# A change to a kernel

A Trainium2 kernel in raw Bass for eight cores. Each change is traced through the code before it is run; then its result is given, and at the end why.

## The inputs

From the reference program:

~~~python
kernel_name = 'mk_recurrent_d1_jaxref_r8_1e04d5'
~~~

The reference program's inputs, by name, type and shape, before any split over the cores:

~~~text
L0_attn_x: float32 [8, 256, 256]
L0_attn_W_qkv: float32 [8192, 256]
L0_attn_W_z: float32 [4096, 256]
L0_attn_W_b: float32 [32, 256]
L0_attn_W_a: float32 [32, 256]
L0_attn_conv_w: float32 [8192, 1, 4]
L0_attn_dt_bias: float32 [32]
L0_attn_A_log: float32 [32]
L0_attn_norm_w: float32 [128]
L0_attn_W_out: float32 [256, 4096]
L0_ffn_rw1: float32 [256, 128]
L0_ffn_rw2: float32 [128, 8]
L0_ffn_w1: float32 [8, 256, 1024]
L0_ffn_b1: float32 [8, 1024]
L0_ffn_w2: float32 [8, 1024, 256]
L0_ffn_b2: float32 [8, 256]
~~~

## The kernel

This version passes the check below. Parts that the changes do not touch are left out, as marked.

~~~python
from collections import namedtuple
from contextlib import ExitStack
import numpy as np
import concourse.bass as bass
from concourse import mybir
F32 = mybir.dt.float32
F16 = mybir.dt.float16
ALU = mybir.AluOpType
ACT = mybir.ActivationFunctionType
AX_X = mybir.AxisListType.X
P = 128
H = 256
KH = H // P
T = 256
NE = 8
# ... lines 16 to 21 stand in the diff
LAG = 4
LOPARTS = 4
HW = FW + OW
LOPART = HW // LOPARTS
RRING = 3
WRING = 8
PRE = 7
ERING = 3
URING = 3
EARLY = 3
SMALL = P + KH * 64 + KH * P + NE + NE + 1 + 1
ROUTE_EXP = 3
# ... lines 34 to 39 stand in the diff
    for m in range(2 * half, 2 * half + 2):
        out = S["raw_ps"][half][:, m % 2 * T:(m % 2 + 1) * T]
        for n, (w, x) in enumerate(((wh, xh), (wl, xh), (wh, xl))):
            for k in range(KH):
                last = nc.tensor.matmul(out, w[:, j % WRING, k * 768 + m * P:k * 768 + (m + 1) * P], x[:, k, :],
                                        start=(n == 0 and k == 0), stop=(n == 2 and k == KH - 1))
    return last
def tap_weight(S, j, m, tap):
    n = j * 16 + m * 4 + tap
    return S["cw"][:, n:n + 1]
def newest_tap(nc, S, j, half):
    for m in range(2 * half, 2 * half + 2):
        ins = nc.scalar.activation(S["cv"][:, m, :], S["raw_ps"][half][:, m % 2 * T:(m % 2 + 1) * T], ACT.Copy,
                                   scale=tap_weight(S, j, m, 3))
    return ins
def older_tap(nc, S, j, half, tap):
    old, cv = 3 - tap, S["cv"]
    for m in range(2 * half, 2 * half + 2):
        src = S["raw_ps"][half][:, m % 2 * T:(m % 2 + 1) * T - old]
        ins = nc.vector.scalar_tensor_tensor(cv[:, m, old:], src, tap_weight(S, j, m, tap), cv[:, m, old:],
                                             ALU.mult, ALU.add)
    return ins
def conv_silu(nc, S, half):
    return nc.scalar.activation(S["act4"][:, 2 * half:2 * half + 2, :], S["cv"][:, 2 * half:2 * half + 2, :], ACT.Silu)
def front_phase(nc, A, S, NB, NHK):
    NT = NB * 2
# ... lines 66 to 79 left out
    with ExitStack() as c:
        def sb(name, shape, dt=F32):
            return c.enter_context(nc.sbuf_tensor(name, shape, dt))
        def sem(name):
            return c.enter_context(nc.semaphore(name))
        def bank(name, shape):
            return c.enter_context(nc.psum_tensor(name, shape, F32))
        xs, xh, xl, accf, ident = S["xs"], S["xh"], S["xl"], S["accf"], S["ident"]
        raw = sb("expert_raw", [P, URING, W1])
        wh = sb("expert_hi", [P, 2 * ERING, W1], F16)
        wl = sb("expert_lo", [P, 2 * ERING, W1], F16)
# ... lines 91 to 103 left out
        xoh, xol = (sums[:, i * N:(i + 1) * N].bitcast(F16).rearrange("p (k n) -> p k n", k=KH) for i in range(2))
        h1 = sums[:, 2 * N:4 * N].rearrange("p (s n) -> p s n", s=2)
        consts = sb("small_inputs", [P, SMALL])
        part = dict(zip(("ident", "wab", "rw1", "rw2", "rank", "dtb", "alog"),
                        np.cumsum([0, P, KH * W2, KH * P, NE, NE, 1]).tolist()))
        cut = lambda n, w: consts[:, part[n]:part[n] + w]
        wab, rw1, rw2, rank = cut("wab", KH * W2), cut("rw1", KH * P), cut("rw2", NE), cut("rank", NE)
        dtb, alog = cut("dtb", 1)[0:32], cut("alog", 1)[0:32]
        wabh = sb("wabh", [P, KH * W2], F16)
        wabl = sb("wabl", [P, KH * W2], F16)
        rw1h = sb("rw1h", [P, KH * P], F16)
        rw1l = sb("rw1l", [P, KH * P], F16)
# ... lines 116 to 136 left out
        gh = sb("hidden_hi", [P, IC, N], F16)
        gl = sb("hidden_lo", [P, IC, N], F16)
        gb1 = sb("gelu_b1", [P, NE * IC])
        gb1s = sb("gelu_b1_hi_lo", [P, NE * IC, 2], F16)
# ... lines 141 to 145 left out
        pm = bank("misc_ps", [P, 512])
# ... lines 147 to 150 left out
        hid_ps = [bank(f"hid_ps{i}", [P, 2 * N]) for i in range(2)]
        out_ps = [bank(f"expert_ps{i}", [P, NT, H]) for i in range(2)]
        tail = bank("tail_ps", [P, 512])
# ... lines 154 to 201 left out
        s_id = sem("f16_constants")
# ... lines 203 to 215 left out
        def _(sp):
# ... lines 217 to 226 left out
            for n in ("nmask32", "cw", "nw", "b1"):
# ... lines 228 to 246 left out
        def _(pool):
            g = nc.gpsimd
            def lo(u, part):
                pool.wait_ge(s_hi, UPARTS * u + part + 1)
                cols = slice(part * W1PART, (part + 1) * W1PART)
                g.tensor_tensor(wl[:, u % (2 * ERING), cols], raw[:, u % URING, cols], wh[:, u % (2 * ERING), cols],
# ... lines 253 to 265 left out
            rstd_of(slice(0, NT), 0)
# ... lines 267 to 269 left out
            for n in range(NU):
                if n == 4:
                    rstd_of(slice(NT, NT + OEARLY), 1)
                if n == rest_slot + NREST:
                    rstd_of(slice(NT + OEARLY, NT + NTO), 2)
# ... lines 275 to 277 left out
        def _(act):
            a = nc.scalar
            def xT_hi(p):
# ... lines 281 to 284 left out
                a.copy(dst[:].rearrange("p k (t c) -> p t k c", t=NT), pt[:]).then_inc(s_xh, 1)
# ... lines 286 to 290 left out
            def hi(u, part):
# ... lines 292 to 298 left out
                cols = slice(part * W1PART, (part + 1) * W1PART)
                a.copy(wh[:, u % (2 * ERING), cols], raw[:, u % URING, cols]).then_inc(s_hi, 1)
# ... lines 301 to 306 left out
            a.copy(ab[:], pp[0:W2, 0]).then_inc(s_abc, 1)
            router_hidden(0)
            act.wait_ge(s_c2, 64)
            for n in range(NU):
# ... lines 311 to 319 left out
                a.copy(gh[:, n % IC], g32[n % GRING][:]).then_inc(s_gh, 1)
                if n == 0:
                    a.activation(gb1[:], S["b1"][:], ACT.Gelu).then_inc(s_gb, 1)
                if n == 2:
                    act.wait_ge(s_gb, 1)
                    a.copy(gb1s[:, :, 0], gb1[:]).then_inc(s_gb, 1)
# ... lines 326 to 350 left out
            a.copy(gateT.rearrange("e s n -> e (s n)"), hid_ps[0][0:NE, :]).then_inc(s_gcc, 1)
            act.wait_ge(s_cgr, 1)
            a.copy(biasr, hid_ps[1][0:NE, 0:H]).then_inc(s_cgc, 1)
# ... lines 354 to 359 left out
        def _(dve):
            v = nc.vector
            n_r, n_v = [0], [0]
            def chain(ins, s, n):
                n[0] += 1
                ins.then_inc(s, 1)
                dve.wait_ge(s, n[0])
            def decay(ins):
                chain(ins, s_v, n_v)
            def route(ins):
                chain(ins, s_r, n_r)
            def ln_stats(src, tiles, t0):
                for t in tiles:
                    last = v.bn_stats(stats[:, t0 + t, :], src[:, t, :])
# ... lines 374 to 379 left out
            def normed(dst, src, t):
                return v.tensor_scalar(dst, src, mv[:, t, 0:1], rstd[:, t:t + 1], ALU.subtract, ALU.mult)
            def xT_lo(p):
                dve.wait_ge(s_xh, p + 1)
                src, dst = (xh, xl) if p == 0 else (xoh, xol)
# ... lines 385 to 387 left out
                v.tensor_tensor(pairs(dst), pt[:], pairs(src), ALU.subtract).then_inc(s_xl, 1)
            def probabilities(r, k):
# ... lines 390 to 392 left out
                route(v.tensor_tensor(r.t0[:], r.lg[:], r.red[:].unsqueeze(2).to_broadcast(wide), ALU.subtract))
            def choose(r, m, w):
                wide = [P, r.tiles, NE]
                route(v.tensor_reduce(w[:], r.pr[:], AX_X, ALU.max))
                route(v.tensor_tensor(m[:], r.pr[:], w[:].unsqueeze(2).to_broadcast(wide), ALU.is_equal))
                route(v.tensor_tensor(m[:], m[:], rank.unsqueeze(1).to_broadcast(wide), ALU.mult))
                route(v.tensor_reduce(r.red[:], m[:], AX_X, ALU.max))
                route(v.tensor_tensor(m[:], m[:], r.red[:].unsqueeze(2).to_broadcast(wide), ALU.is_equal))
            def softmax(r, k):
# ... lines 402 to 405 left out
                route(v.tensor_tensor(r.pr[:], r.t0[:], r.red[:].unsqueeze(2).to_broadcast(wide), ALU.mult))
            def second(r):
                route(v.scalar_tensor_tensor(r.pr[:], r.m0[:], -4.0, r.pr[:], ALU.mult, ALU.add))
# ... lines 409 to 421 left out
            v.tensor_copy(ident[:], cut("ident", P)).then_inc(s_sw, 1)
# ... lines 423 to 426 left out
            def beta():
                dve.wait_ge(s_a, 2)
                decay(v.tensor_scalar(nega[:], expa[:], -1.0, None, ALU.mult))
# ... lines 430 to 432 left out
            def decays_to_rows():
# ... lines 434 to 440 left out
                decay(v.tensor_tensor_scan(gb[0:32, :], dcut[:], zrow, 0.0, ALU.mult, ALU.add))
            def head_hi(h, part):
                dve.wait_ge(S["s_wld"][h % RRING], 16 * (h // RRING + 1))
                cols = slice(part * LOPART, (part + 1) * LOPART)
                v.tensor_copy(S["wh"][:, h % WRING, cols], S["wraw"][:, h % RRING, cols]).then_inc(s_hh, 1)
            def head_lo(h, part):
# ... lines 447 to 449 left out
                cols = slice(part * LOPART, (part + 1) * LOPART)
                v.tensor_tensor(S["wl"][:, h % WRING, cols], S["wraw"][:, h % RRING, cols], S["wh"][:, h % WRING, cols],
# ... lines 452 to 457 left out
            def add(e):
# ... lines 459 to 461 left out
                for t in range(NT):
                    last = v.scalar_tensor_tensor(accf[:, t, :], out_ps[e % 2][:, t, :], S["gate"][:, t, e:e + 1],
                                                  accf[:, t, :], ALU.mult, ALU.add)
                last.then_inc(s_acc, 1)
            wide_own = [P, NT, NE]
            spread = lambda w: w[:].unsqueeze(2).to_broadcast(wide_own)
            for n in range(NU):
# ... lines 469 to 487 left out
                if n == 8:
                    route(v.tensor_tensor(own.m0[:], own.m0[:], spread(own.w0), ALU.mult))
                    route(v.tensor_tensor(own.m1[:], own.m1[:], spread(own.w1), ALU.mult))
                    route(v.tensor_tensor(S["gate"][:], own.m0[:], own.m1[:], ALU.add))
                if rest_slot <= n < rest_slot + NREST:
                    k = OEARLY + 2 * (n - rest_slot)
                    last = ln_stats(xo, range(k, k + 2), NT)
                    if n == rest_slot + NREST - 1:
                        last.then_inc(s_st, 1)
                if n == rest_slot + NREST:
                    ln_mean_var(range(OEARLY, NTO), NT, 2)
                if n == 11:
# ... lines 500 to 505 stand in the diff
                if n and head_part(n - 1):
                    head_lo(*head_part(n - 1))
                if n + 2 in pair_slot:
                    p = pair_slot[n + 2]
                    dve.wait_ge(s_rstd, 2 if 2 * p <= OEARLY else 3)
                    for t in range(2 * p, 2 * p + 2):
                        last = normed(xo[:, t - NT, :], xo[:, t - NT, :], t)
                    last.then_inc(s_xn, 1)
                if n in pair_slot:
                    xT_lo(pair_slot[n])
                if n >= PLAG and (n - PLAG) % IC == IC - 1:
# ... lines 517 to 539 left out
                if n == route_slot + 12:
                    dve.wait_ge(s_cnt, 1)
                    route(v.tensor_scalar(actv[:], pct, 0.0, None, ALU.is_gt))
                    act0 = actv[:, 0:NE].unsqueeze(1).to_broadcast(wide_own)
                    act1 = actv[:, NE:2 * NE].unsqueeze(1).to_broadcast(wide_own)
                    route(v.tensor_tensor(a0[:], act0, spread(own.w0), ALU.mult))
                    route(v.tensor_tensor(a1[:], act1, spread(own.w1), ALU.mult))
# ... lines 547 to 555 left out
            decay(v.tensor_scalar(S["ngin"][:], S["col"][:, :, 0:32], -1.0, None, ALU.mult))
# ... lines 557 to 561 left out
        def _(pe):
            mm = nc.tensor.matmul
            def transposes(p):
# ... lines 565 to 567 left out
                for t in range(NT):
                    src = xn[:, t] if p == 0 else xo[:, NT * (p - 1) + t]
                    for k in range(KH):
                        last = nc.tensor.transpose(pt[:, t, k, :], src[:, k * P:(k + 1) * P], ident[:])
                last.then_inc(s_tr, 1)
            def project(out, ws, width, p):
                hi, lo = (xh, xl) if p == 0 else (xoh, xol)
                for n, (w, x) in enumerate(((ws[0], hi), (ws[1], hi), (ws[0], lo))):
                    for k in range(KH):
                        last = mm(out, w[:, k * width:(k + 1) * width], x[:, k, :],
# ... lines 578 to 586 left out
            def logits(p):
# ... lines 588 to 590 left out
                for t in range(NT):
                    out = plg[0][:, t] if p == 0 else plg[1][:, NT * (p - 1) + t]
                    last = mm(out, h1[:, p % 2, t * P:(t + 1) * P], rw2, start=True, stop=True)
                last.then_inc(s_lg, 1)
            def hidden(n):
# ... lines 596 to 601 left out
                for m, (w, x) in enumerate(((wh, xh), (wl, xh), (wh, xl))):
                    for kk in range(KH):
                        last = mm(hid_ps[n % 2][:, 0:N], w[:, half, kk * I + k * P:kk * I + (k + 1) * P], x[:, kk, :],
                                  start=(m == 0 and kk == 0), stop=(m == 2 and kk == KH - 1))
                last.then_inc(s_hid, 1)
            def product(n):
# ... lines 608 to 614 left out
                for t in range(NT):
                    for m, (x, w) in enumerate(((gh, wh), (gh, wl), (gl, wh))):
                        last = mm(out_ps[e % 2][:, t, :], x[:, k, t * P:(t + 1) * P], w[:, half, k * H:(k + 1) * H],
                                  start=(k == 0 and m == 0 and t == 0), stop=(k == IC - 1 and m == 2),
                                  skip_group_check=True)
                last.then_inc(s_out, 1)
            def bias_only(e):
# ... lines 622 to 624 left out
                for h in range(KH):
                    for k in range(IC):
                        cols = slice(k * H + h * P, k * H + (h + 1) * P)
                        mm(cg[:, e, h, :], wh[:, half, cols], gb1s[:, e * IC + k, :], start=(k == 0), stop=False,
                           skip_group_check=True)
                        last = mm(cg[:, e, h, 0:1], wl[:, half, cols], gb1s[:, e * IC + k, 0:1], start=False,
                                  stop=(k == IC - 1), skip_group_check=True)
# ... lines 632 to 638 left out
            for n in range(NU + PLAG):
# ... lines 640 to 659 left out
                if n == route_slot + 11:
                    pe.wait_ge(s_r, GATE_STEPS + ROUTE_STEPS)
                    pe.wait_ge(s_cst, 6)
                    mm(pct, ones[:], own.cnt[:], start=True, stop=False)
                    mm(pct, ones[:], oth.cnt[:], start=False, stop=True).then_inc(s_cnt, 1)
            pe.wait_ge(s_gc, 1)
            pe.wait_ge(s_g32, NU)
            for s, w in enumerate((a0, a1)):
                for t in range(NT):
                    last = nc.tensor.transpose(hid_ps[0][0:NE, s * N + t * P:s * N + (t + 1) * P], w[:, t, :], ident[:])
            last.then_inc(s_gcT, 1)
            pe.wait_ge(s_cgT, 1)
            for h in range(KH):
                last = nc.tensor.transpose(hid_ps[1][0:NE, h * P:(h + 1) * P], biasT[:, h, :], ident[:])
# ... lines 674 to 678 left out
            for t in range(NT):
                tok = slice(t * P, (t + 1) * P)
                mm(out_ps[0][:, t, :], gateT[:, 0, tok], b2r, start=True, stop=False)
                last = mm(out_ps[0][:, t, :], gateT[:, 1, tok], biasr, start=False, stop=True)
            last.then_inc(s_to, 1)
            pe.wait_ge(s_v, 9)
            for t in range(NT):
                last = nc.tensor.transpose(pgt[:, t, :], gb[:, t * P:(t + 1) * P], ident[0:W2, 0:W2])
            last.then_inc(s_gt, 1)
def attention_phase(nc, A, S, NB, NHK):
    NT = NB * 2
    NJ = NB * NHK
    ident, id16 = S["ident"], S["id16"]
    xh, xl, acca, accf, xs = S["xh"], S["xl"], S["acca"], S["accf"], S["xs"]
    with ExitStack() as c:
        def sb(name, shape, dt=F32):
            return c.enter_context(nc.sbuf_tensor(name, shape, dt))
        def ring(name, shape, dt=F32):
            return [sb(f"{name}{i}", shape, dt) for i in range(RING)]
        def sem(name):
            return c.enter_context(nc.semaphore(name))
# ... lines 700 to 707 left out
        qkT = ring("qkT", [P, 2, 2, 2, P], F16)
        vtok = ring("v_tok", [P, 2, 2, P])
        sz = ring("silu_z", [P, 2, 2, P])
        dbc = ring("decay_rows", [P, 2, T])
        Ib = sb("identity_beta", [P, 4, P])
        Eb = sb("E_strict_beta", [P, 4, P])
        E1b = sb("E_incl_beta", [P, 4, P])
        kw = sb("k_weighted", [P, 2, P])
        kwh = ring("k_weighted_hi", [P, 2, P], F16)
        kwl = ring("k_weighted_lo", [P, 2, P], F16)
        A32 = sb("A32", [P, 4, P])
        M32 = sb("M32", [P, 4, P])
        Ah = ring("A_hi", [P, 4, P], F16)
# ... lines 721 to 728 stand in the diff
        Dh = [sb(f"D_hi{i}", [P, 2, P], F16) for i in range(2)]
        rh = sb("residual", [P, 2, P], F16)
        Dl = [sb(f"D_lo{i}", [P, 2, P], F16) for i in range(2)]
        Sh = sb("S_hi", [P, 2, P], F16)
        Sl = sb("S_lo", [P, 2, P], F16)
        QS = sb("q_state", [P, 2, P])
        o1 = sb("o_chunk1", [P, 2, P])
        y = ring("y", [P, 2, 2, P])
        ysq = sb("y_sq", [P, 4, P])
        ysum = sb("y_sq_sum", [P, 4])
        yme = sb("y_mean_sq_eps", [P, 4])
        yr = sb("y_rms", [P, 4])
        yn = sb("y_unit", [P, 4, P])
# ... lines 742 to 749 stand in the diff
        raw_z = shared[3]
        tok_qk, tok_v = units(shared[1]), units(shared[3])
        chan_qk = units(shared[2])
        sims = shared[0][:].rearrange("p (c x t) -> p c x t", c=2, x=2)
        outs = [units(shared[0])[:, 0:2], units(shared[3])[:, 0:2]]
        chan_y = units(shared[0])
        prod = shared[0]
        s_dbc = [c.enter_context(nc.semaphore(f"decay_rows_loaded{i}")) for i in range(RING)]
        s_ssum = c.enter_context(nc.semaphore("ssq_summed"))
# ... lines 759 to 764 stand in the diff
        s_kws = sem("k_weighted")
        s_kwt = sem("k_weighted32")
        s_kw = sem("k_weighted_lo_ready")
        s_Al = sem("A_lo_ready")
        s_Ml = sem("M_lo_ready")
        s_yr = sem("y_rms_ready")
        s_yn = sem("y_unit_ready")
        s_raw = S["s_raw"]
        s_z = sem("z_in_psum")
        s_tqk = sem("qk_tok_in_psum")
        s_tv = sem("v_tok_in_psum")
        s_T = sem("qkT_in_psum")
        s_kk = sem("kk_qk_in_psum")
        s_P = [sem(f"inv_P_in_psum{i}") for i in range(2)]
# ... lines 779 to 781 left out
        s_dd = [sem(f"correction_in_psum{i}") for i in range(2)]
# ... lines 783 to 795 left out
        s_X = [sem(f"inv_X_copied{i}") for i in range(2)]
# ... lines 797 to 811 left out
        s_M = sem("M_ready")
        s_nP = [sem(f"neg_P_ready{i}") for i in range(2)]
        s_r = [sem(f"residual_ready{i}") for i in range(2)]
        s_Sl = sem("S_lo_ready")
        s_R1 = sem("R1_ready")
        s_o1 = sem("o_chunk1_ready")
        s_y = [sem("y_ready0"), sem("y_ready1")]
        s_yss = sem("y_ss_ready")
        s_yl = sem("yT_lo_ready")
        s_acc = sem("out_added")
        s_fin = sem("final_step")
        def side(q, a):
# ... lines 824 to 831 stand in the diff
            eng.wait_ge(s, n + 1)
        def spare(eng, s, n, slots=1):
            if n >= slots:
                eng.wait_ge(s, n + 1 - slots)
        def take(x, uses):
            for back, readers in uses:
                if 0 <= x.j - back < NJ:
                    for s in readers:
                        ready(nc.tensor, s, x.j - back)
                    return
        def take_level(x, uses):
            for back, level, ch in uses:
                if 0 <= x.j - back < NJ:
                    ready(nc.tensor, s_nP[ch], (x.j - back) * NLEV + level)
                    return
        def drive(step):
            for s in range(NJ + LAG):
                def at_lag(lag, stage, *args):
                    if 0 <= s - lag < NJ:
                        stage(Step(s - lag, (s - lag) % RING), *args)
# ... lines 852 to 854 left out
        def _(sp):
            def load(x):
                spare(sp, s_E1b, x.j, RING)
                sp.dma_start(dbc[x.p][:], A["dscr"][2 * x.j:2 * x.j + 2, :]
                             .partition_broadcast(P)).then_inc(s_dbc[x.p], 16)
                h = x.j + RRING
                if PRE <= h < NHK:
                    sp.wait_ge(s_wlo, LOPARTS * (h - RRING + 1))
                    sp.dma_start(wraw[:, h % RRING], A["wattn"][h]).then_inc(s_wld[h % RRING], 16)
            def step(at_lag):
                at_lag(0, load)
            sp.wait_ge(S["s_dst"], 16)
            drive(step)
            sp.wait_ge(s_fin, 1)
            sp.dma_start(A["out"].rearrange("(n p) h -> p n h", p=P), xs[:, 0:NT, :]).then_inc(s_done, 16)
            sp.wait_ge(s_done, 16)
# ... lines 871 to 876 stand in the diff
                    if h >= WRING:
                        ready(pool, s_out, h - WRING)
                    g.dma_start(wh[:, h % WRING], A["wattn"][h]).then_inc(s_whd[h % RRING], 16)
            def head_lo(x, part):
                h = x.j + 2
                if PRE <= h < NHK:
                    if part == 0:
                        pool.wait_ge(s_wld[h % RRING], 16 * (h // RRING + 1))
                        pool.wait_ge(s_whd[h % RRING], 16 * ((h - PRE) // RRING + 1))
                    cols = slice(part * LOPART, (part + 1) * LOPART)
                    g.tensor_tensor(wl[:, h % WRING, cols], wraw[:, h % RRING, cols], wh[:, h % WRING, cols],
                                    ALU.subtract).then_inc(s_wlo, 1)
            def entering(x):
                spare(pool, s_E1b, x.j)
                spare(pool, s_Eb, x.j)
                for ch in range(2):
                    b = S["col"][:].rearrange("p n w -> p (n w)")[:, ch * 64 + 32 + 2 * x.j:ch * 64 + 34 + 2 * x.j]
                    ins = g.tensor_tensor(four(Ib)[:, :, ch], ident[:].unsqueeze(1).to_broadcast([P, 2, P]),
                                          b.unsqueeze(2).to_broadcast([P, 2, P]), ALU.mult)
                ins.then_inc(s_Ib, 1)
# ... lines 897 to 900 left out
            def unit(x):
                ready(pool, s_ssq, x.j)
                spare(pool, s_qkn, x.j)
                g.tensor_tensor(rn[:], ssq[:], S["half"][:], ALU.pow).then_inc(s_rn, 1)
            def weigh_k(x):
# ... lines 906 to 908 left out
                spare(pool, s_S, x.j, RING)
                wend = E1b[:].rearrange("p (v c) t -> p v c t", v=2)[:, :, 0, P - 1:P].to_broadcast([P, 2, P])
                k0 = qkn[:, 0:1, :].to_broadcast([P, 2, P])
                g.tensor_tensor(kw[:], k0, wend, ALU.mult).then_inc(s_kwt, 1)
                g.tensor_tensor(kwh[x.p][:], k0, wend, ALU.mult).then_inc(s_kws, 1)
# ... lines 914 to 917 left out
            def A_lo(x):
                ready(pool, s_Ah, x.j)
                spare(pool, s_rs[1], x.j, RING)
                g.tensor_tensor(Al[x.p][:], A32[:], Ah[x.p][:], ALU.subtract).then_inc(s_Al, 1)
            def M_lo(x):
                ready(pool, s_Mh, x.j)
                spare(pool, s_o[1], x.j, RING)
                g.tensor_tensor(Ml[x.p][:], M32[:], Mh[x.p][:], ALU.subtract).then_inc(s_Ml, 1)
            def gated_1(x):
                ready(pool, s_o1, x.j)
                ready(pool, s_sz, x.j)
                spare(pool, s_ysq, x.j, RING)
                spare(pool, s_yn, x.j, RING)
                g.tensor_tensor(y[x.p][:, 1], o1[:], sz[x.p][:, 1], ALU.mult).then_inc(s_y[1], 1)
# ... lines 932 to 935 left out
            def y_unit(x):
                ready(pool, s_yr, x.j)
                spare(pool, s_yT, x.j)
                g.tensor_tensor(yn[:], y[x.p][:].rearrange("p c v t -> p (c v) t"),
                                yr[:].unsqueeze(2).to_broadcast([P, 4, P]), ALU.mult).then_inc(s_yn, 1)
            def step(at_lag):
# ... lines 942 to 944 left out
                at_lag(0, unit)
# ... lines 946 to 958 left out
        def _(act):
# ... lines 960 to 967 left out
            def silu_z(x):
                ready(act, s_z, x.j)
                spare(act, s_y[0], x.j, RING)
                spare(act, s_y[1], x.j, RING)
# ... lines 972 to 982 left out
            def v_tok(x):
                ready(act, s_tv, x.j)
                spare(act, s_R1, x.j, RING)
                spare(act, s_r[0], x.j, RING)
                a.copy(vtok[x.p][:].rearrange("p v c t -> p (v c) t"), tok_v).then_inc(s_vt, 1)
            def qk_hi(x):
                ready(act, s_T, x.j)
                spare(act, s_KQ, x.j, RING)
                spare(act, s_kk, x.j, RING)
                a.copy(side(qkT[x.p], 0), chan_qk).then_inc(s_qkh, 1)
            def A_hi(x):
                ready(act, s_A, x.j)
                spare(act, s_rs[1], x.j, RING)
                a.copy(Ah[x.p][:], A32[:]).then_inc(s_Ah, 1)
            def M_hi(x):
                ready(act, s_M, x.j)
                spare(act, s_o[1], x.j, RING)
                a.copy(Mh[x.p][:], M32[:]).then_inc(s_Mh, 1)
            def grow(x, k, ch):
# ... lines 1002 to 1011 stand in the diff
                    spare(act, s_d[1], x.j)
                    a.copy(Rh[:], vtok[x.p][:, :, 0, :]).then_inc(s_Rh[0], 1)
                else:
                    ready(act, s_R1, x.j)
                    a.copy(Rh[:], R1[:]).then_inc(s_Rh[1], 1)
            def D_hi(x, ch):
                ready(act, s_d[ch], x.j)
                spare(act, s_o[ch], x.j)
                if ch == 0:
                    spare(act, s_S, x.j)
                a.copy(Dh[ch][:], b_s[:, 0:2, :]).then_inc(s_Dh[ch], 1)
            def D_lo(x, ch):
                ready(act, s_dd[ch], x.j)
                a.copy(Dl[ch][:], b_s[:, 0:2, :]).then_inc(s_Dl[ch], 1)
            def S_hi(x):
                ready(act, s_S, x.j)
                spare(act, s_KQ, x.j)
                a.copy(Sh[:], b_s[:, 0:2, :]).then_inc(s_Sh, 1)
# ... lines 1030 to 1035 left out
            def y_square(x):
# ... lines 1037 to 1039 left out
                for n in range(4):
                    ins = a.activation(ysq[:, n, :], y[x.p][:, n // 2, n % 2, :], ACT.Square, accum_out=ysum[:, n:n + 1])
                ins.then_inc(s_ysq, 1)
# ... lines 1043 to 1046 left out
            def step(at_lag):
                at_lag(2, silu, 1)
                at_lag(3, grow, 5, 0)
                at_lag(4, y_square)
                at_lag(3, grow, 5, 1)
                at_lag(2, A_hi)
                at_lag(3, grow, 6, 0)
                at_lag(0, newest, 0)
                at_lag(3, D_hi, 0)
                at_lag(3, grow, 6, 1)
                at_lag(2, grow, 0, 0)
                at_lag(2, M_hi)
                at_lag(2, grow, 0, 1)
                at_lag(2, v_tok)
                at_lag(3, D_lo, 0)
                at_lag(2, grow, 1, 0)
                at_lag(4, y_hi)
                at_lag(3, S_hi)
                at_lag(2, grow, 1, 1)
                at_lag(1, newest, 1)
                at_lag(2, grow, 2, 0)
                at_lag(0, silu, 0)
                at_lag(2, grow, 2, 1)
                at_lag(3, right_side, 1)
                at_lag(3, q_state)
                at_lag(2, grow, 3, 0)
                at_lag(3, D_hi, 1)
                at_lag(1, silu_z)
                at_lag(2, grow, 3, 1)
                at_lag(1, qk_hi)
                at_lag(2, grow, 4, 0)
# ... lines 1078 to 1080 left out
                at_lag(2, grow, 4, 1)
            drive(step)
        @block.vector
        def _(dve):
# ... lines 1085 to 1097 left out
            def unit(x):
                ready(dve, s_rn, x.j)
                spare(dve, s_T, x.j)
                spare(dve, s_kws, x.j)
                v.tensor_tensor(qkn[:], tok_qk, rn[:].unsqueeze(2).to_broadcast([P, 4, P]), ALU.mult).then_inc(s_qkn, 1)
            def qk_T(x):
                ready(dve, s_qkh, x.j)
                v.tensor_tensor(side(qkT[x.p], 1), chan_qk, side(qkT[x.p], 0), ALU.subtract).then_inc(s_qkT, 1)
            def decays(x):
# ... lines 1107 to 1110 left out
                dve.wait_ge(s_dbc[x.p], 16 * (x.j // RING + 1))
                v.tensor_tensor_scan(E1b[:].rearrange("p u t -> p (u t)"), dbc[x.p][:].rearrange("p v t -> p (v t)"),
                                     Ib[:].rearrange("p u t -> p (u t)"), 0.0, ALU.mult, ALU.add).then_inc(s_E1b, 1)
            def matrix_A(x):
                ready(dve, s_kk, x.j)
                ready(dve, s_Eb, x.j)
                spare(dve, s_Ah, x.j)
                spare(dve, s_Al, x.j)
                for w in range(2):
                    ins = v.tensor_tensor(four(A32)[:, w], sims[:, :, 0, :], four(Eb)[:, w], ALU.mult)
                ins.then_inc(s_A, 1)
            def matrix_M(x):
                ready(dve, s_kk, x.j)
                ready(dve, s_E1b, x.j)
                spare(dve, s_Mh, x.j)
                spare(dve, s_Ml, x.j)
                for w in range(2):
                    ins = v.tensor_tensor(four(M32)[:, w], sims[:, :, 1, :], four(E1b)[:, w], ALU.mult)
# ... lines 1129 to 1143 stand in the diff
                                ALU.subtract).then_inc(s_r[ch], 1)
            def S_lo(x):
                ready(dve, s_Sh, x.j)
                v.tensor_tensor(Sl[:], b_s[:, 0:2, :], Sh[:], ALU.subtract).then_inc(s_Sl, 1)
            def right_side_1(x):
                ready(dve, s_KQ, x.j)
                for w in range(2):
                    ins = v.scalar_tensor_tensor(R1[:, w, :], b_s[:, w, :], since_start("ngin", x, 32, w), vtok[x.p][:, w, 1, :],
                                                 ALU.mult, ALU.add)
                ins.then_inc(s_R1, 1)
            def gated_0(x):
                ready(dve, s_o[0], x.j)
                ready(dve, s_sz, x.j)
                spare(dve, s_ysq, x.j, RING)
                spare(dve, s_yn, x.j, RING)
                v.tensor_tensor(y[x.p][:, 0], outs[0], sz[x.p][:, 0], ALU.mult).then_inc(s_y[0], 1)
# ... lines 1160 to 1164 left out
            def y_norm(x):
                ready(dve, s_ysq, x.j)
                spare(dve, s_yr, x.j)
                v.tensor_scalar(yme[:], ysum[:], 1.0 / P, 1e-6, ALU.mult, ALU.add).then_inc(s_yss, 1)
            def y_lo(x):
                ready(dve, s_yh, x.j)
                v.scalar_tensor_tensor(yT[:, 1], chan_y, S["nw"][:, 0:1], yT[:, 0], ALU.mult, ALU.subtract).then_inc(s_yl, 1)
            def add(x):
# ... lines 1173 to 1176 left out
                else:
                    dve.wait_ge(s_mul, 2)
                    v.tensor_tensor(dst, prod[:], gate, ALU.mult).then_inc(s_acc, 1)
            def branches(x):
                if x.j == NJ - 2:
                    ready(dve, s_acc, x.j)
                    dve.wait_ge(s_sg, 1)
                    v.tensor_tensor(acca[:], acca[:], accf[:], ALU.mult).then_inc(s_mul, 1)
                    dve.wait_ge(s_mul, 1)
                    v.tensor_tensor(xs[:, 0:NT], xs[:, 0:NT], acca[:], ALU.add).then_inc(s_mul, 1)
            def step(at_lag):
# ... lines 1188 to 1195 left out
                at_lag(1, unit)
# ... lines 1197 to 1228 left out
        def _(pe):
            mm = nc.tensor.matmul
# ... lines 1231 to 1242 left out
            def project_z(x):
# ... lines 1244 to 1246 left out
                for t in range(2):
                    for n, (w, xn) in enumerate(((wh, xh), (wl, xh), (wh, xl))):
                        for k in range(KH):
                            last = mm(raw_z[:, t * H:(t + 1) * H], xn[:, k, t * P:(t + 1) * P], w[:, slot, k * 768 + 512:(k + 1) * 768],
                                      start=(n == 0 and k == 0), stop=(n == 2 and k == KH - 1))
                last.then_inc(s_z, 1)
            def qk_to_tokens(x):
                take(x, [(1, (s_cv[1],))])
                ready(pe, s_silu[0], x.j)
                for n, (m, ch) in enumerate(((1, 0), (1, 1), (0, 0), (0, 1))):
                    last = nc.tensor.transpose(tok_qk[:, n, :], act4[:, m, ch * P:(ch + 1) * P], ident[:])
                last.then_inc(s_tqk, 1)
            def v_to_tokens(x):
                take(x, [(2, (s_o1,)), (0, (s_sz,))])
                ready(pe, s_silu[1], x.j)
                for w in range(2):
                    for ch in range(2):
                        last = nc.tensor.transpose(tok_v[:, 2 * w + ch, :], act4[:, 2 + w, ch * P:(ch + 1) * P], ident[:])
                last.then_inc(s_tv, 1)
            def to_channels(x):
                take(x, [(-1, (s_cv[0],)), (1, (s_qkT,))])
                ready(pe, s_qkn, x.j)
                for ch in range(2):
                    for n in range(2):
                        last = nc.tensor.transpose(chan_qk[:, ch * 2 + n, :], qkn[:, 2 * n + ch, :], ident[:])
                last.then_inc(s_T, 1)
            def similarities(x):
                take(x, [(2, (s_y[0],)), (3, (s_acc,)), (3, (s_yl,)), (1, (s_A, s_M,))])
                ready(pe, s_qkT, x.j)
                for ch in range(2):
                    for n, (a, b) in enumerate(((0, 0), (0, 1), (1, 0))):
                        last = mm(sims[:, ch].rearrange("p x t -> p (x t)"), qkT[x.p][:, a, ch, 0, :],
                                  qkT[x.p][:, b, ch].rearrange("p x t -> p (x t)"), start=(n == 0), stop=(n == 2))
                last.then_inc(s_kk, 1)
            def unit(ch, w):
                return 2 * w + ch
            P_bank_before = [
             {1: [(1, 6, 1)],
              2: [(0, 1, 1)],
              3: [(0, 2, 1)],
              4: [(0, 3, 1)],
              5: [(0, 4, 1)],
              6: [(0, 5, 1)]},
             {1: [(0, 1, 0)],
              2: [(0, 2, 0)],
              3: [(0, 3, 0)],
              4: [(0, 4, 0)],
              5: [(0, 5, 0)],
              6: [(0, 6, 0)]}]
# ... lines 1296 to 1330 stand in the diff
                    ready(pe, s_QS, x.j)
                for w in range(2):
                    last = mm(b_s[:, w, :], XF[x.p][:, 2 * ch + w, :], Rh[:, w, :], start=True, stop=True)
                last.then_inc(s_d[ch], 1)
            def residual(x, ch):
                ready(pe, s_Dh[ch], x.j)
                ready(pe, s_Al, x.j)
                for w in range(2):
                    for m, lhs in enumerate((id16[:, 0:P], Ah[x.p][:, unit(ch, w), :], Al[x.p][:, unit(ch, w), :])):
                        last = mm(b_s[:, w, :], lhs, Dh[ch][:, w, :], start=(m == 0), stop=(m == 2))
                last.then_inc(s_rs[ch], 1)
            def correct(x, ch):
                ready(pe, s_r[ch], x.j)
                for w in range(2):
                    last = mm(b_s[:, w, :], XF[x.p][:, 2 * ch + w, :], rh[:, w, :], start=True, stop=True)
                last.then_inc(s_dd[ch], 1)
            def outputs(x, ch):
# ... lines 1348 to 1353 left out
                for w in range(2):
                    for m, (a, d) in enumerate(((Mh, Dh), (Ml, Dh), (Mh, Dl))):
                        last = mm(outs[ch][:, w, :], a[x.p][:, unit(ch, w), :], d[ch][:, w, :], start=(m == 0), stop=(m == 2))
                last.then_inc(s_o[ch], 1)
            def state(x):
                ready(pe, s_Dl[0], x.j)
                ready(pe, s_kw, x.j)
                for w in range(2):
                    for m, (a, d) in enumerate(((kwh, Dh), (kwl, Dh), (kwh, Dl))):
                        last = mm(b_s[:, w, :], a[x.p][:, w, :], d[0][:, w, :], start=(m == 0), stop=(m == 2))
                last.then_inc(s_S, 1)
            def on_state(x):
                ready(pe, s_Sl, x.j)
                for n in range(2):
                    for m, (a, d) in enumerate(((0, Sh), (0, Sl), (1, Sh))):
                        last = mm(b_s[:, 2 * n:2 * n + 2, :].rearrange("p v t -> p (v t)"), qkT[x.p][:, a, 1, n, :],
                                  d[:].rearrange("p v t -> p (v t)"), start=(m == 0), stop=(m == 2))
                last.then_inc(s_KQ, 1)
            def y_T(x):
                take(x, [(-2, (s_A, s_M,)), (0, (s_y[0],))])
                ready(pe, s_yn, x.j)
                for w in range(4):
                    last = nc.tensor.transpose(chan_y[:, w, :], yn[:, w, :], ident[:])
                last.then_inc(s_yT, 1)
            def out(x):
# ... lines 1379 to 1381 left out
                for ch in range(2):
                    for w in range(2):
                        for m, (a, wt) in enumerate(((0, wh), (0, wl), (1, wh))):
                            last = mm(prod[:, ch * H:(ch + 1) * H], yT[:, a, 2 * ch + w, :], wt[:, slot, FW + w * H:FW + (w + 1) * H],
# ... lines 1386 to 1434 left out
def build(nc, A, NB, NHK):
    NT, N = NB * 2, NB * T
    with ExitStack() as c:
        def sb(name, shape, dt=F32):
            return c.enter_context(nc.sbuf_tensor(name, shape, dt))
        def sem(name):
            return c.enter_context(nc.semaphore(name))
        S = {
            "xs": sb("x_tok", [P, NT, H]),
            "xh": sb("xT_hi", [P, KH, N], F16),
            "xl": sb("xT_lo", [P, KH, N], F16),
            "accf": sb("ffn_sum", [P, NT, H]),
# ... lines 1447 to 1454 stand in the diff
            "half": sb("minus_half", [P, 4]),
            "col": sb("gin_beta_cols", [P, NT, 64]),
            "ngin": sb("neg_gin_cols", [P, NT, 32]),
            "gate": sb("gate", [P, NT, NE]),
            "dcut": sb("decay_rows_cut", [32, N]),
        }
        S["wraw"] = sb("w_raw", [P, RRING, HW])
        S["wh"] = sb("w_hi", [P, WRING, HW], F16)
        S["wl"] = sb("w_lo", [P, WRING, HW], F16)
        S["s_wld"] = [sem(f"head_loaded{i}") for i in range(RRING)]
        S["s_whd"] = [sem(f"head_hi_loaded{i}") for i in range(RRING)]
        S["s_wlo"] = sem("head_lo_split")
        S["raw_ps"] = [c.enter_context(nc.psum_tensor(n, [P, 512], F32)) for n in ("qk_ps", "v_ps")]
# ... lines 1468 to 1472 left out
        S["s_t1"] = [sem(f"conv_tap1{i}") for i in range(2)]
        S["s_t2"] = [sem(f"conv_tap2{i}") for i in range(2)]
        S["s_t3"] = [sem(f"newest_tap{i}") for i in range(2)]
        S["s_raw"] = [sem(f"qk_v_raw_in_psum{i}") for i in range(2)]
        front_phase(nc, A, S, NB, NHK)
        attention_phase(nc, A, S, NB, NHK)
def shape_constants():
    t = np.arange(P)
    ident = np.eye(P, dtype=np.float32)
    masks = np.zeros((P, NLEV, P), np.float32)
    for k in range(NLEV):
# ... lines 1484 to 1491 stand in the diff
    import numpy as np
    import concourse.bacc as bacc
    from concourse.bass_utils import run_bass_kernel_spmd
    g = lambda a: np.asarray(a)
    x = g(L0_attn_x)
    NB = x.shape[0] // CORES
    wqkv, wz, wout = g(L0_attn_W_qkv), g(L0_attn_W_z), g(L0_attn_W_out)
    NHK = wz.shape[0] // 256
    K = NHK * P
    q, k, v = wqkv[:K].reshape(NHK, P, H), wqkv[K:2 * K].reshape(NHK, P, H), wqkv[2 * K:].reshape(NHK, 2 * P, H)
    front = np.concatenate([q, k, v, wz.reshape(NHK, 2 * P, H)], axis=1)
    front = front.reshape(NHK, 768, KH, P).transpose(0, 3, 2, 1).reshape(NHK, P, FW)
    outw = wout.T.reshape(NHK, 2, P, H).transpose(0, 2, 1, 3).reshape(NHK, P, OW)
    wattn = np.concatenate([front, outw], axis=2)
    cw = g(L0_attn_conv_w)[:, 0, :]
    cw = np.stack([cw[:K].reshape(NHK, P, 4), cw[K:2 * K].reshape(NHK, P, 4),
                   cw[2 * K:].reshape(NHK, 2, P, 4)[:, 0], cw[2 * K:].reshape(NHK, 2, P, 4)[:, 1]], axis=1)
    cw = cw.transpose(2, 0, 1, 3).reshape(P, NHK * 16)
    def col32(a):
        out = np.zeros((P, 1), np.float32)
        out[:a.shape[0], 0] = a
        return out
    def rows32(w):
        out = np.zeros((32, H), np.float32)
        out[:w.shape[0]] = w
        return out
    wab = np.concatenate([rows32(g(L0_attn_W_a)), rows32(g(L0_attn_W_b))], axis=0).reshape(64, KH, P).transpose(2, 1, 0)
    w1 = g(L0_ffn_w1).reshape(NE, KH, P, I).transpose(0, 2, 1, 3).reshape(NE, P, KH * I)
    w2 = g(L0_ffn_w2).reshape(NE, IC, P, H).transpose(0, 2, 1, 3).reshape(NE, P, IC * H)
    ident, masks, rank = shape_constants()
    arrays = {
        "wattn": wattn,
        "wffn": np.concatenate([w1, w2], axis=2),
        "cw": cw,
        "small": np.concatenate([ident, wab.reshape(P, -1),
                                 g(L0_ffn_rw1).reshape(KH, P, P).transpose(1, 0, 2).reshape(P, KH * P), g(L0_ffn_rw2),
                                 rank, col32(g(L0_attn_dt_bias)), col32(g(L0_attn_A_log))], axis=1),
        "nmask32": masks,
# ... lines 1530 to 1533 left out
    arrays = {f"in_{n}": np.ascontiguousarray(a) for n, a in arrays.items()}
    per_core = [{**arrays, "in_x": np.ascontiguousarray(np.roll(x, -c * NB, axis=0).reshape(-1, H))}
# ... lines 1536 to 1543 left out
    return np.concatenate([r.results[c]["out"].reshape(NB, T, H) for c in range(CORES)], axis=0)
~~~

## The check

Each version is built for the chip and then run in the instruction-level simulator with its race detector on. The run must end, and the outputs must be finite and agree with the reference within bounds. A version can fail by a data race, a semaphore race, a deadlock, NaN or inf, wrong values, a read of memory that it has not written, or a refusal by the build. The simulator fills memory that was never written with NaN and refuses most reads of bytes that still belong to an earlier tile.

## Change 1, to the kernel above

~~~diff
--- before.py
+++ after.py
@@ -16,6 +16,7 @@
 I = 1024
 IC = I // P
 NLEV = 7
+HB = P // 2
 FW = KH * 768
 OW = 2 * H
 RING = 3
@@ -34,6 +35,8 @@
 ROUTE_STEPS = ROUTE_EXP + 16
 GATE_STEPS = ROUTE_STEPS + 3
 CORES = 8
+HALVES = (slice(0, HB), slice(HB, P))
+TOP, BOTTOM = HALVES
 Step = namedtuple("Step", "j p")
 def raw_product(nc, S, j, half):
     wh, wl, xh, xl = S["wh"], S["wl"], S["xh"], S["xl"]
@@ -500,6 +503,8 @@
                     dve.wait_ge(s_c2, 64)
                     v.tensor_copy(S["id16"][:].rearrange("p (n t) -> p n t", n=4),
                                   ident[:].unsqueeze(1).to_broadcast([P, 4, P])).then_inc(s_id, 1)
+                    for h in HALVES:
+                        v.tensor_copy(S["idhalf"][h], ident[h, h].unsqueeze(1).to_broadcast([HB, 4, HB])).then_inc(s_id, 1)
                     v.tensor_copy(S["nmask"][:], S["nmask32"][:]).then_inc(s_id, 1)
                 if head_part(n):
                     head_hi(*head_part(n))
@@ -721,8 +726,9 @@
         Al = ring("A_lo", [P, 4, P], F16)
         Mh = ring("M_hi", [P, 4, P], F16)
         Ml = ring("M_lo", [P, 4, P], F16)
-        XX = [sb(f"X_XT{i}", [P, 4, 2, P], F16) for i in range(2)]
-        nP = sb("neg_P", [P, 4, P], F16)
+        XX = [sb(f"X_XT{i}", [P, 4, 2, HB], F16) for i in range(2)]
+        nP = sb("neg_P", [P, 4, HB], F16)
+        idhalf = S["idhalf"]
         XF = ring("XT_final", [P, 4, P], F16)
         Rh = sb("R_hi", [P, 2, P], F16)
         R1 = sb("R1", [P, 2, P])
@@ -742,8 +748,8 @@
         yT = sb("yT", [P, 2, 4, P], F16)
         def bank(name, shape, dt=F32):
             return c.enter_context(nc.psum_tensor(name, shape, dt))
-        b_P = bank("b_P", [P, 4, P])
-        b_X = bank("b_X", [P, 4, 2, P])
+        b_P = bank("b_P", [P, 4, HB])
+        b_X = [bank(f"b_X{i}", [P, 4, 2, HB]) for i in range(2)]
         b_s = bank("b_s", [P, 4, P])
         shared = [bank("b_shared0", [P, 512]), S["raw_ps"][1], S["raw_ps"][0], bank("b_shared3", [P, 512])]
         units = lambda bk: bk[:].rearrange("p (u t) -> p u t", u=4)
@@ -759,6 +765,8 @@
         s_done = c.enter_context(nc.semaphore("output_stored"))
         s_sg = c.enter_context(nc.semaphore("gate_silu"))
         s_mul = c.enter_context(nc.semaphore("branches_multiplied"))
+        s_XF0 = sem("XT_final_corner_cleared")
+        s_XFd = [sem(f"XT_final_diagonal_copied{i}") for i in range(2)]
         s_rn = sem("rnorm_ready")
         s_Eb = sem("E_strict_beta_ready")
         s_Ib = sem("identity_beta_ready")
@@ -824,8 +832,6 @@
             return q[:, a].rearrange("p c x t -> p (c x) t")
         def four(m):
             return m[:].rearrange("p (v c) t -> p v c t", v=2)
-        def width(k):
-            return P if k < NLEV - 1 else P // 2
         def since_start(cols, x, width, w):
             return S[cols][:].rearrange("p n w -> p (n w)")[:, width + 2 * x.j + w:width + 2 * x.j + w + 1]
         def ready(eng, s, n):
@@ -871,6 +877,9 @@
         @block.gpsimd
         def _(pool):
             g = nc.gpsimd
+            for i in range(RING):
+                g.memset(XF[i][BOTTOM, :, 0:HB], 0.0).then_inc(s_XF0, 1)
+            pool.wait_ge(s_XF0, RING)
             def head_hi(x):
                 h = x.j + 3
                 if PRE <= h < NHK:
@@ -1002,10 +1011,14 @@
                 ready(act, s_Z[ch], x.j * NLEV + k)
                 u = slice(2 * ch, 2 * ch + 2)
                 if k < NLEV - 1:
-                    a.copy(XX[(k + 1) % 2][:, u], b_X[:, u]).then_inc(s_X[ch], 1)
+                    a.copy(XX[(k + 1) % 2][:, u], b_X[ch][:, 0:2]).then_inc(s_X[ch], 1)
+                    if k == NLEV - 2:
+                        spare(act, s_dd[ch], x.j, RING)
+                        for h in HALVES:
+                            ins = a.copy(XF[x.p][h, u, h], b_X[ch][h, 0:2, 1, :])
+                        ins.then_inc(s_XFd[ch], 1)
                 else:
-                    spare(act, s_dd[ch], x.j, RING)
-                    a.copy(XF[x.p][:, u], b_X[:, u, 1, :]).then_inc(s_X[ch], 1)
+                    a.copy(XF[x.p][TOP, u, BOTTOM], b_X[ch][TOP, 0:2, 0, :]).then_inc(s_X[ch], 1)
             def right_side(x, ch):
                 if ch == 0:
                     ready(act, s_vt, x.j)
@@ -1129,15 +1142,19 @@
                 ins.then_inc(s_M, 1)
             def mask(x, k, ch):
                 n = x.j * NLEV + k
+                u = slice(2 * ch, 2 * ch + 2)
                 spare(dve, s_Z[ch], n)
                 if k == 0:
                     ready(dve, s_Ah, x.j)
-                    src = four(Ah[x.p])[:, :, ch, :]
-                else:
-                    ready(dve, s_P[ch], x.j * (NLEV - 1) + (k - 1))
-                    src = b_P[:, 2 * ch:2 * ch + 2, 0:width(k)]
-                v.tensor_tensor(nP[:, 2 * ch:2 * ch + 2, 0:width(k)], src,
-                                S["nmask"][:, k:k + 1, 0:width(k)].to_broadcast([P, 2, width(k)]), ALU.mult).then_inc(s_nP[ch], 1)
+                    for h in HALVES:
+                        ins = v.tensor_tensor(nP[h, u, :], four(Ah[x.p])[h, :, ch, h],
+                                              S["nmask"][h, 0:1, :].to_broadcast([HB, 2, HB]), ALU.mult)
+                    ins.then_inc(s_nP[ch], 1)
+                    return
+                ready(dve, s_P[ch], x.j * (NLEV - 1) + (k - 1))
+                h, n_h = (slice(0, P), P) if k < NLEV - 1 else (BOTTOM, HB)
+                v.tensor_tensor(nP[h, u, :], b_P[h, u, :], S["nmask"][h, k:k + 1, :].to_broadcast([n_h, 2, HB]),
+                                ALU.mult).then_inc(s_nP[ch], 1)
             def residual(x, ch):
                 ready(dve, s_rs[ch], x.j)
                 v.tensor_tensor(rh[:], vtok[x.p][:, :, 0, :] if ch == 0 else R1[:], b_s[:, 0:2, :],
@@ -1296,35 +1313,43 @@
             def level_P(x, k, ch):
                 take_level(x, P_bank_before[ch][k])
                 ready(pe, s_X[ch], x.j * NLEV + (k - 1))
-                cols = width(k)
                 for w in range(2):
-                    last = mm(b_P[:, 2 * ch + w, 0:cols], Ah[x.p][:, unit(ch, w), :], XX[k % 2][:, 2 * ch + w, 0, 0:cols],
-                              start=True, stop=True)
+                    u, mat = 2 * ch + w, Ah[x.p][:, unit(ch, w), :]
+                    if k < NLEV - 1:
+                        for h in HALVES:
+                            last = mm(b_P[h, u, :], mat[h, h], XX[k % 2][h, u, 0, :], start=True, stop=True)
+                    else:
+                        last = mm(b_P[BOTTOM, u, :], mat[TOP, BOTTOM], XX[k % 2][TOP, u, 0, :], start=True, stop=True)
                 last.then_inc(s_P[ch], 1)
             def level_X(x, k, ch):
                 ready(pe, s_nP[ch], x.j * NLEV + k)
                 if k == 0:
                     spare(pe, s_X[ch], x.j * NLEV)
-                    mm(b_X[:, 2 * ch:2 * ch + 2].rearrange("p u a t -> p (u a t)"), id16[:, 0:P], id16[:],
-                       start=True, stop=False, skip_group_check=True)
-                for u in range(2 * ch, 2 * ch + 2):
-                    side = lambda a: b_X[:, u, a, :]
-                    grow = lambda a, lhs, rhs: mm(side(a), lhs, rhs, start=False, stop=True, skip_group_check=True)
+                    mm(b_X[ch][:, 0:2].rearrange("p u a t -> p (u a t)"), id16[:, 0:P],
+                       idhalf[:].rearrange("p n t -> p (n t)"), start=True, stop=False, skip_group_check=True)
+                if k == NLEV - 1:
+                    ready(pe, s_XFd[ch], x.j)
+                for w in range(2):
+                    u, xx = 2 * ch + w, XX[k % 2]
+                    grow = lambda h, a, lhs, rhs: mm(b_X[ch][h, w, a, :], lhs, rhs, start=False, stop=True, skip_group_check=True)
                     if k == 0:
-                        grow(0, nP[:, u, :], id16[:, 0:P])
-                        last = grow(1, id16[:, 0:P], nP[:, u, :])
+                        for h in HALVES:
+                            grow(h, 0, nP[h, u, :], idhalf[h, 0, :])
+                        for h in HALVES:
+                            last = grow(h, 1, idhalf[h, 0, :], nP[h, u, :])
+                    elif k < NLEV - 1:
+                        for h in HALVES:
+                            grow(h, 0, xx[h, u, 1, :], nP[h, u, :])
+                        for h in HALVES:
+                            last = grow(h, 1, nP[h, u, :], xx[h, u, 1, :])
                     else:
-                        xt = XX[k % 2][:, u, 1, :]
-                        if k < NLEV - 1:
-                            grow(0, xt, nP[:, u, :])
-                            last = grow(1, nP[:, u, :], xt)
-                        else:
-                            cols = width(k)
-                            last = mm(b_X[0:cols, u, 1, :], nP[:, u, 0:cols], xt, start=False, stop=True, skip_group_check=True)
+                        last = mm(b_X[ch][TOP, w, 0, :], nP[BOTTOM, u, :], xx[BOTTOM, u, 1, :], start=True, stop=True)
                 last.then_inc(s_Z[ch], 1)
             def solve(x, ch):
                 ready(pe, s_Rh[ch], x.j)
                 ready(pe, s_X[ch], x.j * NLEV + (NLEV - 1))
+                if x.j == 0:
+                    pe.wait_ge(s_XF0, RING)
                 if ch == 0:
                     spare(pe, s_Dl[1], x.j)
                 else:
@@ -1447,8 +1472,9 @@
             "acca": sb("attn_sum", [P, NT, H]),
             "ident": sb("identity", [P, P]),
             "id16": sb("identity4_16", [P, 4 * P], F16),
-            "nmask32": sb("level_masks32", [P, NLEV, P]),
-            "nmask": sb("level_masks", [P, NLEV, P], F16),
+            "nmask32": sb("level_masks32", [P, NLEV, HB]),
+            "nmask": sb("level_masks", [P, NLEV, HB], F16),
+            "idhalf": sb("identity_halves_16", [P, 4, HB], F16),
             "cw": sb("conv_w", [P, NHK * 16]),
             "nw": sb("norm_w", [P, 1]),
             "b1": sb("b1", [P, NE * IC]),
@@ -1484,8 +1510,11 @@
         b = t >> k
         masks[:, k, :] = -((b[:, None] % 2 == 1) & (b[None, :] == b[:, None] - 1)).astype(np.float32)
     masks[:, 0, :] = masks[:, 0, :].T
+    top = t < HB
+    folded = np.where(top[:, None, None], masks[:, :, :HB], masks[:, :, HB:])
+    folded[:, NLEV - 1, :] = -(~top[:, None]).astype(np.float32)
     rank = np.tile(np.arange(NE, 0, -1, dtype=np.float32), (P, 1))
-    return ident, masks, rank
+    return ident, np.ascontiguousarray(folded), rank
 def kernel(L0_attn_x, L0_attn_W_qkv, L0_attn_W_z, L0_attn_W_b, L0_attn_W_a, L0_attn_conv_w, L0_attn_dt_bias,
            L0_attn_A_log, L0_attn_norm_w, L0_attn_W_out, L0_ffn_rw1, L0_ffn_rw2, L0_ffn_w1, L0_ffn_b1, L0_ffn_w2,
            L0_ffn_b2):
~~~

### Trace

1. Diff in order.
 - Constants: `HB = 64`, `HALVES`, `TOP`, `BOTTOM`.
 - Front DVE at n == 11: two copies into `S["idhalf"]`, each incrementing `s_id`.
 - Attention SBUF: `XX` becomes [P,4,2,64], `nP` becomes [P,4,64], and `idhalf` is aliased.
 - PSUM: `b_P` [P,4,64]; `b_X` becomes two tensors [P,4,2,64].
 - Semaphores: `s_XF0`, `s_XFd[2]`. `width` is removed.
 - Pool: three memsets of `XF[i][BOTTOM, :, 0:HB]`.
 - ACT `grow`, DVE `mask`, PE `level_P` and `level_X`: rewritten in halves. `solve` gains a wait.
 - `build`: `nmask32` and `nmask` shrink, `idhalf` is added. Host: folded masks.

2. Host masks. For k = 0..5 the masked pairs lie in one block of 2^(k+1) ≤ 64 rows, so the nonzeros stay in the diagonal halves. `np.where` takes columns 0:64 for rows below 64 and 64:128 for the rest: shape (128,7,64), as `[P, NLEV, HB]` needs. At k = 6 the original is −1 on rows ≥ 64, columns < 64; the folded form is −1 on all 64 columns of the bottom rows. Only BOTTOM of level 6 is read. The DRAM declaration is not printed.

3. Algebra. A matmul gives lhsT.T @ rhs. Let Ah = L^T, a=0 hold X and a=1 hold X^T. Level 0: `grow(h, 0, nP, idhalf)` adds nP^T and `grow(h, 1, idhalf, nP)` adds nP, each 64×64 per half. Levels 1–5: `mat[h, h]` transposed times `XX[h,u,0]` is L_hh X_hh. Is dropping the off-diagonal product right? The masks below level 6 would have zeroed it, and X is block diagonal until then. Level 6: `mat[TOP, BOTTOM]` transposed is L[bottom, top]; times X_top it gives rows 64–127. Then `nP[BOTTOM]` transposed times `xx[BOTTOM,u,1]` is X^T[top, bottom]. The copy goes to `XF[TOP, u, BOTTOM]`; the diagonals come from `b_X[ch][h, 0:2, 1, :]`. The remaining corner of an upper triangular X^T is zero, which the memset supplies. The values agree.

4. Start bits of `b_X`. At k = 0 the full matmul writes 256 columns over 128 partitions: `id16` transposed times `idhalf` [P,256] puts I64 in every (w, a) and half. It has start=True, so bits are cleared, then set. Later `grow` calls have start=False and add. At k = 6, start=True for w=0 and again for w=1 clears bits on partitions 0–63. Does that lose data? Only bits are cleared, both outputs are single matmuls, and the next item reinitialises with start=True.

5. PE tiles. Halves use rows 0–63 to partitions 0–63 and rows 64–127 to partitions 64–127: one bank, different quadrants. The Trainium skill's PSUM page places the measured row-tile collision on one bank × quadrant. Level 6 crosses: `level_P` goes from rows 0–63 to partitions 64–127. Could it overlap the level-5 tile from rows 64–127 into the same quadrants? `ready(pe, s_X[ch], 7j+5)` is met only after `grow` 5, so level_P 5 on this chain has finished. The other chain's last write is closed by `take_level`: ch 0 level 6 waits for nP of ch 1 level 5, and ch 1 level 6 waits for nP of ch 0 level 6. `level_X` 6 writes partitions 0–63 from rows 64–127 after nP 6, hence after Z 5. Both w of each use one row tile.

6. ACT reads of `b_X` against PE. `grow` 5 copies `XX[0]`, incrementing `s_X`, then copies two diagonals, incrementing `s_XFd` on the second. Level 6 of `level_P` may start after `s_X`, but writes `b_P`. Level 6 of `level_X` writes the bank that ACT may still be reading; `ready(pe, s_XFd[ch], x.j)` waits for j+1: 1 at j=0, NJ at the last. At k = 0 of the next item `spare(pe, s_X[ch], 7j)` waits for 7j, which includes the level-6 copy. ACT is a strict FIFO.

7. XF ring. Readers are `solve` and `correct`; `s_dd[ch]` counts the later one. The spare moved from k = 6 to k = 5, before the first XF write. At j=3 it waits for 1; `correct` of item 0 belongs to lag 3 of step 3, while `grow` 5 of item 3 runs at step 6. No cycle. The k = 6 write follows on the same queue.

8. Corner. Pool writes `XF[0..2][BOTTOM, :, 0:64]`, `s_XF0` reaching 3; the first `solve` of each chain, at x.j == 0, waits for 3. ACT's writes miss those columns, so nothing rewrites the corner later. Could the memset touch front-phase bytes still in use? The persistent buffers, `dcut` included, come from `build`. The code joining the two blocks is left out. Memset into fp16 SBUF at partition 64 is legal on Pool.

9. `mask`. k = 0: `Ah` and `nmask` both start at 0, then both at 64, so no pair of SBUF inputs differs in quadrant. The increment sits on the second op. `spare(s_Z[ch], n)` guards `nP`. For k = 1..5 `b_P[0:P]` has both halves written; at k = 6 only BOTTOM is written, and only BOTTOM is read. PSUM is one input only.

10. XX. `grow` 0 writes `XX[1]`, last read at level 5; `grow` 5 writes `XX[0]`, last read at level 4, behind s_Z. `grow` 1 of the next item writes `XX[0]` after level 6 of the last. Shapes [P,2,2,64] match on both sides.

11. `s_id` now counts to 4, all from DVE. Any wait on it stands in left-out lines. `idhalf[h]` is [64,4,64] from `ident[h, h]` broadcast, read beside the existing `id16` copy of `ident`. All 128 partitions are written before attention.

12. PSUM layout. Each `b_X` is 4·2·64·4 = 2048 B, one bank, with 1024 B used. `b_P` is 4·64·4 = 1024 B, where it was 2048 B. Does `b_X[0]` begin in the same bank? If tensors were packed by bytes, `level_P`'s start=True would clear `b_X[0]`'s bits, and PE would write beside DVE reads. If each tensor gets a bank, the total is 2 raw + b_P + 2 + b_s + 2 shared = 8, exactly full. The printed lines do not show the placement, so this stays a risk and not a finding.

13. Space and semaphores. `nmask32` drops 1792 B, `nmask` 896 B, `idhalf` adds 512 B, XX and nP shrink. Three new semaphores.

14. Weighing. No step reached a failure. The riskiest new access is `level_X` 6 overwriting a bank while ACT copies the diagonals; `ready(pe, s_XFd[ch], x.j)` closes it. The half-bank `b_P` is the residual doubt. The forecast is a pass.

Verdict before the run: it passes the check (chance of passing: 77 in 100).

### Result

The version passed the check. It also gave the right result on a Trainium2 chip.

## Why change 1 passed

A near version failed with a data race:

~~~text
RaceCondition: Serialization hazard (Pool instruction with Q7 core 0 writing SBUF partitions 64-79 then Pool instruction with Q7 core 4 writing SBUF partitions 64-79): the earlier instruction is Pool instruction #84 and engine Pool is only synchronized with Pool instructions through #81 when the current instruction issues; two Q7 cores both reading, or both writing, the same 16 SBUF partitions at the same time can corrupt data and hang the Pool engine (seen on trn2 hardware). Make the Pool engine wait for the earlier instruction's completion before it issues the current one.
Earlier instruction:
[cut]
~~~

From that version to this one:

~~~diff
--- before.py
+++ after.py
@@ -880,4 +880,5 @@
             for i in range(RING):
                 g.memset(XF[i][BOTTOM, :, 0:HB], 0.0).then_inc(s_XF0, 1)
+            pool.wait_ge(s_XF0, RING)
             def head_hi(x):
                 h = x.j + 3
~~~

The deciding rule comes from the message. In a Pool compute instruction the Q7 cores are counted from the operand's start partition, and two cores writing the same 16 partitions at once can corrupt data and hang the Pool engine, as seen on trn2 hardware. A skill page adds that consecutive Pool instructions are no barrier between cores.

`g.memset(XF[i][BOTTOM, :, 0:HB], 0.0)` starts at partition 64, so core 0 writes 64-79. A Pool instruction over all 128 partitions has core 4 on 64-79. The two need not share bytes. The three memsets raise `s_XF0` to 3, and `pool.wait_ge(s_XF0, RING)` holds Pool at 3 before its first step work.

The near version lacks only that wait. Its message names core 0, then core 4, both writing 64-79, with Pool synchronized only through #81 and the earlier instruction #84. That fits the last memset followed by a later full-width Pool write. This pair is likely, since the instruction text is cut. The PE wait `pe.wait_ge(s_XF0, RING)` in `solve` protects the reader of the zero corner and does not hold Pool.

The kernel before the change had no memsets here. The given version also ran correctly on a chip; the near version on a chip is not run.

The trace in hindsight. The gap is in step 8: it closes the memset with "legal on Pool" and traces only the `solve` wait, never `pool.wait_ge(s_XF0, RING)` or the next Pool instruction. Step 14 then names the `b_X` overwrite as riskiest; its guard is real, but the near version failed elsewhere. The algebra, the start bits and the `s_XFd` order (steps 3, 4, 6) do support the pass.

Step 12 left bank placement open. The correct runs show no harm from it, though they do not print the placement. Step 8 left the joining code unseen, and step 11 left open whether `s_id` is waited on; the result gives no sign of a fault in either.

To carry over. When a change adds a Pool compute instruction that starts at a partition other than 0, map its Q7 cores from that start and compare them with the neighbouring Pool instructions.
